# A change to a kernel

A Trainium2 kernel in raw Bass. Each change is traced through the code before it is run; then its result is given, and at the end why.

## The inputs

From the reference program:

~~~python
kernel_name = 'mk_xattn_ffn_d1_seqx_r4_0b6527'
~~~

The reference program's inputs, by name, type and shape:

~~~text
x: float32 [8, 512, 256]
ctx_1024: float32 [8, 512, 256]
L0_xattn_Wq: float32 [256, 256]
L0_xattn_bq: float32 [256]
L0_xattn_Wk: float32 [256, 256]
L0_xattn_bk: float32 [256]
L0_xattn_Wv: float32 [256, 256]
L0_xattn_bv: float32 [256]
L0_xattn_Wo: float32 [256, 256]
L0_xattn_bo: float32 [256]
L0_ffn_gate_w: float32 [8, 256]
L0_ffn_expert_bias: float32 [8]
L0_ffn_w_up: float32 [8, 1024, 256]
L0_ffn_w_down: float32 [8, 256, 1024]
~~~

## The kernel

This version passes the check below. Parts that the changes do not touch are left out, as marked.

~~~python
from contextlib import ExitStack
import numpy as np
import concourse.bass as bass
from concourse import mybir
F32 = mybir.dt.float32
F16 = mybir.dt.float16
I32 = mybir.dt.int32
ALU = mybir.AluOpType
ACT = mybir.ActivationFunctionType
AX = mybir.AxisListType
P = 128
BATCH, SEQ, D = 8, 512, 256
TOKENS = BATCH * SEQ
TILES = TOKENS // P
HC = D // P
HEADS, DK, BLOCK = 16, 16, 64
PAIRS = HEADS // 2
STRIPS = 4
NB = P // BLOCK
E, I, TOPK = 8, 1024, 2
IC = I // P
SUBS = 2
SLOTS = SUBS * P
SLOT_TILES = TOKENS * TOPK // SLOTS + E - 1
UNITS = SUBS * SLOT_TILES
WSTEPS = 4 * E
WCOLS = HC * I // 2
EXPERT_COLS = HC * I
X_SCALE = 2048.0
W_SCALE = 256.0
G_SCALE = 256.0
CTX_SCALE = 64.0
LN_EPS = 1e-5
GATE_EPS = 1e-6
VCOLS = 2 * DK + 1
C_ID, C_MASK, C_BQ, C_BK, C_BV, C_GATE, C_GATE_B, C_END = np.cumsum([0, P, 2, HC, HC, 2, HC * E, E]).tolist()
R_TRI, R_ONES, R_IOTA, R_DESC, R_GRP, R_P, R_STEP, R_PAD, R_END = np.cumsum(
# ... lines 38 to 53 left out
def program(nc, x, ctx_t, w_qk, w_vo, bo, weights, small, route_consts, out):
    es = ExitStack()
    with es:
        def sb(name, shape, dt=F32):
            return es.enter_context(nc.sbuf_tensor(name, shape, dt))
        def sem(name):
            return es.enter_context(nc.semaphore(name))
        xn_rows = nc.dram_tensor("xn_rows", [TOKENS, D], F32, kind="Internal").ap()
        y_rows = nc.dram_tensor("y_rows", [TOPK * TOKENS + 2 * SLOTS, D], F32, kind="Internal").ap()
# ... lines 63 to 71 left out
        ident = cst[:, C_ID:C_ID + P]
        bq_s, bk_s, bv_s = (cst[:, n:n + 2] for n in (C_BQ, C_BK, C_BV))
        gate_w = cst[:, C_GATE:C_GATE_B].rearrange("p (c e) -> p c e", c=HC)
        gate_bias = cst[:, C_GATE_B:C_END]
        AREA = 11500
        area = sb("area", [P, AREA])
        at = [0]
        def carve(cols, dt=F32):
            n = cols if dt != F16 else cols // 2
            v = area[:, at[0]:at[0] + n]
            at[0] += n
            assert at[0] <= AREA, at[0]
            return v if dt == F32 else v.bitcast(dt)
# ... lines 85 to 93 left out
        ctx = [carve(D).rearrange("p (c n) -> p c n", c=HC) for _ in range(2)]
        q_m = carve(HC * 2 * P).rearrange("p (c b h n) -> p c b h n", c=HC, b=NB, h=2)
        q_b = carve(HC * P).rearrange("p (c n) -> p c n", c=HC)
        k_bd = carve(HC * NB * STRIPS * BLOCK).rearrange("p (c b s k) -> p c b s k", c=HC, b=NB, s=STRIPS)
        v_x = [carve(PAIRS * NB * VCOLS).rearrange("p (s c b x) -> p s c b x", s=STRIPS, c=HC, b=NB) for _ in range(2)]
        prob = carve(PAIRS * P)
        prob_t_flat = carve(PAIRS * P)
        prob_t = prob_t_flat.rearrange("p (h n) -> p h n", h=PAIRS)
        wv_flat = prob_t_flat[:, 0:HC * D]
        wv_s = wv_flat.rearrange("p (c n) -> p c n", c=HC)
        o_n = carve(D).rearrange("p (b n) -> p b n", b=NB)
        o_t = carve(D).rearrange("p (h n) -> p h n", h=2)
        xn2 = carve(D)
        row_max = carve(PAIRS * NB)
        o_sum = carve(PAIRS * NB)
        stats1, stats2 = carve(6), carve(6)
        mv1, mv2 = [carve(2) for _ in range(2)], [carve(2) for _ in range(2)]
        ve1, ve2 = carve(1), carve(1)
        rs1, rs2 = [carve(1) for _ in range(2)], [carve(1) for _ in range(2)]
        at[0] = staging_at
        rc = carve(R_END)
        at[0] = staging_at + WCOLS
        def etv():
            return carve(E * TILES).rearrange("p (e t) -> p e t", e=E)
        lg_s, ex, eq, oh1, oh2, pos, base, tot, incl, mk, keep = (etv() for _ in range(11))
        lmax, lsum, lrec, m1, m2, i1, i2, den, drec = (carve(TILES) for _ in range(9))
        tiles_e, tin, tex = carve(E), carve(E), carve(E)
        pos_j = carve(TOPK * TILES)
        pos_i, tile_i, slot_i = (carve(TOPK * TILES).bitcast(I32) for _ in range(3))
        tile_f, slot_f = carve(TOPK * TILES, F16), carve(TOPK * TILES, F16)
        RG = 8
        count_rep = carve(RG * P, F16).rearrange("p (s g) -> p s g", g=RG)
        is_slot = [carve(RG * P, F16).rearrange("p (s g) -> p s g", g=RG) for _ in range(2)]
        is_tile = [carve(RG * UNITS, F16).rearrange("p (s g) -> p s g", g=RG) for _ in range(2)]
        tile_val = [carve(RG * 2 * UNITS, F16).rearrange("p (v s g) -> p v s g", g=RG, v=2) for _ in range(2)]
        ecmp = carve(SLOT_TILES * (E - 1)).rearrange("p (k e) -> p k e", e=E - 1)
        ecount = carve(SLOT_TILES)
        pair_f, pad_p, dest_f, wrap1, wrap2, tok_f = (carve(UNITS) for _ in range(6))
        at[0] = 0
        xg = [carve(SUBS * D).rearrange("p (u n) -> p u n", u=SUBS) for _ in range(2)]
        xt_hi, xt_lo = ([carve(HC * SLOTS, F16).rearrange("p (c n) -> p c n", c=HC) for _ in range(2)] for _ in range(2))
        GQ = 4
        g_s = [carve(512) for _ in range(GQ)]
        g_hi, g_lo = ([carve(IC * SLOTS, F16).rearrange("p (c n) -> p c n", c=IC) for _ in range(2)] for _ in range(2))
        y_s = [carve(SUBS * D) for _ in range(2)]
        gidx, didx = ([carve(SUBS).bitcast(I32) for _ in range(2)] for _ in range(2))
        CG = 2
        GROUPS = TILES // CG
        y_in = w_hi[:, :].bitcast(F32).rearrange("p (g j n) -> p g j n", g=GROUPS, j=TOPK)
        f_s, o_s = (w_lo[:, h * 2 * TILES * D:(h + 1) * 2 * TILES * D].bitcast(F32).rearrange("p (t n) -> p t n", t=TILES) for h in range(2))
        at[0] = 0
        c_st = [carve(CG * 6).rearrange("p (t n) -> p t n", t=CG) for _ in range(4)]
        c_mv = [carve(CG * 2).rearrange("p (t n) -> p t n", t=CG) for _ in range(4)]
        c_ve, c_rs, c_nm = (carve(TILES) for _ in range(3))
        neg_half, eps, warm = sb("neg_half", [P, CG]), sb("eps", [P, CG]), sb("warm", [P, 1])
        ps_a = es.enter_context(nc.psum_tensor("ps_a", [P, 4, 512], F32))
        ps_b = es.enter_context(nc.psum_tensor("ps_b", [P, 2, 512], F32))
        ps_c = es.enter_context(nc.psum_tensor("ps_c", [P, 2, 512], F32))
        ps_s = ps_a[:, 0:2, :].rearrange("p a (x s k) -> p (a x) s k", s=STRIPS, k=BLOCK)
        half_bank = lambda m, h: ps_c[:, m, h * 256:(h + 1) * 256].rearrange("p (c n) -> p c n", c=HC)
        ps_v = ps_a[:, 2, 0:D]
        ps_x2t = ps_a[:, 2, D:2 * D].rearrange("p (c n) -> p c n", c=HC)
        ps_wo, ps_lg = ps_a[:, 3, 0:D], ps_a[:, 3, D:D + E]
        ps_xt = ps_ot = half_bank(0, 0)
        ps_q, ps_k = half_bank(1, 0), half_bank(1, 1)
        ps_pt = ps_b[:, :, :].rearrange("p a (h n) -> p (a h) n", n=P)
        ps_o = ps_b[:, :, 0:4 * NB * VCOLS].rearrange("p a (y x) -> p a y x", x=VCOLS)
        ps_wo_last = ps_a[:, 0, 0:D]
        ps_h = ps_a
        ps_y = ps_b
        ps_x = ps_c
        small_in, qk_in, rest_in = sem("small_in"), sem("qk_in"), sem("rest_in")
        x_in = [sem(f"x_in{i}") for i in range(2)]
        ctx_in = [sem(f"ctx_in{i}") for i in range(2)]
        w_in = [sem(f"w_in{i}") for i in range(2)]
        xn2_out = [sem(f"xn2_out{i}") for i in range(2)]
        zeroed = sem("zeroed")
        st1, mv1_r, ve1_r, rs1_r, xn_r = (sem(n) for n in ("st1", "mv1_r", "ve1_r", "rs1_r", "xn_r"))
        st2, mv2_r, ve2_r, rs2_r, xn2_r = (sem(n) for n in ("st2", "mv2_r", "ve2_r", "rs2_r", "xn2_r"))
        bo_added, x1_r, xn2_added = sem("bo_added"), sem("x1_r"), sem("xn2_added")
        xt_ps, xt_r = sem("xt_ps"), sem("xt_r")
        wv_scaled, wv_hi_r, wv_lo_r, ctx_scaled, ctx_hi_r, ctx_lo_r = (
            sem(n) for n in ("wv_scaled", "wv_hi_r", "wv_lo_r", "ctx_scaled", "ctx_hi_r", "ctx_lo_r"))
        q_r, qb_r, k_ps, k_r, v_ps, v_r = (sem(n) for n in ("q_r", "qb_r", "k_ps", "k_r", "v_ps", "v_r"))
        s_ps, max_r, sub_r, p_r, pt_ps, pt_r = (sem(n) for n in ("s_ps", "max_r", "sub_r", "p_r", "pt_ps", "pt_r"))
        o_ps, osum_r, o_r, ot_ps, ot_r, wo_ps = (sem(n) for n in ("o_ps", "osum_r", "o_r", "ot_ps", "ot_r", "wo_ps"))
        x2t_ps, x2t_r, lg_ps, lg_r = (sem(n) for n in ("x2t_ps", "x2t_r", "lg_ps", "lg_r"))
        w_scaled, w_hi_r, w_lo_r = sem("w_scaled"), sem("w_hi_r"), sem("w_lo_r")
        def here(j, u, skew):
            return 2 * j + (u + skew), j + (u + skew) // 2, (u + skew) % 2
        def valid(t):
            return not isinstance(t, int) or 0 <= t < TILES
        FIRST, LAST = 6, TILES - 4
        def steps(eng, lo, step):
            for i in range(lo, FIRST):
                step(i // 2, i % 2)
            with eng.Fori(FIRST // 2, LAST // 2) as j:
                step(j, 0)
                step(j, 1)
            for i in range(LAST, TILES + 5):
                step(i // 2, i % 2)
        def last_out(t):
            return isinstance(t, int) and t == TILES - 1
        def since(eng, s, count):
            if not isinstance(count, int) or count > 0:
                eng.wait_ge(s, count)
        passed = {n: sem(f"passed_{n}") for n in ("dve", "pool")}
        def settled(eng):
            eng.sem_inc(passed["dve" if eng.engine == nc.vector.engine else "pool"], 1)
        block = es.enter_context(nc.Block())
        rt = sem("rt")
        rt_shifted, rt_exp, rt_mask = sem("rt_shifted"), sem("rt_exp"), sem("rt_mask")
        rt_cnt = sem("rt_cnt")
        rt_slot = sem("rt_slot")
        rt_grp = sem("rt_grp")
        rt_grp_used = sem("rt_grp_used")
        rt_pos = sem("rt_pos")
        rt_unit = sem("rt_unit")
        routed = sem("routed")
        gat = [sem(f"gat{i}") for i in range(2)]
        scat = [sem(f"scat{i}") for i in range(2)]
        gidx_r, didx_r = sem("gidx_r"), sem("didx_r")
        gt_ps, xh_r, xl_r, h_ps, g_r, gh_r, gl_r, y_ps, y_r = (
            sem(n) for n in ("gt_ps", "xh_r", "xl_r", "h_ps", "g_r", "gh_r", "gl_r", "y_ps", "y_r"))
        rc_in = sem("rc_in")
        power_r = sem("power_r")
        yin = [sem(f"yin{i}") for i in range(4)]
        outs = sem("outs")
        c_f0, c_f1, c_stats, c_mvr, c_ver, c_rsr, c_nmr, c_ap, c_out = (
            sem(n) for n in ("c_f0", "c_f1", "c_stats", "c_mvr", "c_ver", "c_rsr", "c_nmr", "c_ap", "c_out"))
        MOE_FIRST, MOE_LAST = 4, 36
        def moe_steps(eng, lo, step):
            for k in range(lo, MOE_FIRST):
                step(k // 2, k % 2)
            with eng.Fori(MOE_FIRST // 2, MOE_LAST // 2) as j:
                step(j, 0)
                step(j, 1)
            for k in range(MOE_LAST, SLOT_TILES + 1):
                step(k // 2, k % 2)
        def moe_valid(k):
            return not isinstance(k, int) or 0 <= k < SLOT_TILES
        def group_steps(eng, step, last=GROUPS):
            for g in range(4):
                step(g, 0, g)
            with eng.Fori(1, last // 4) as j:
                for u in range(4):
                    step(4 * j + u, j, u)
            for g in range(last, GROUPS + 4):
                step(g, g // 4, g % 4)
        def group_valid(g):
            return not isinstance(g, int) or 0 <= g < GROUPS
        @block.sync
        def _(sp):
            def step(j, u):
                t, half, b = here(j, u, 3)
                if valid(t):
                    since(sp, x_in[b], 16 * half)
                    sp.dma_start(resid[:, bass.ds(t, 1), :], x[bass.ds(t, 1)].rearrange("a p d -> p a d")).then_inc(x_in[b], 16)
                t, half, b = here(j, u, 1)
                if valid(t):
                    since(sp, v_ps, t - 1)
                    sp.dma_start(ctx[b], ctx_t[bass.ds(t, 1)].rearrange("a p c n -> p (a c) n")).then_inc(ctx_in[b], 16)
                t, half, b = here(j, u, 1)
                if valid(t):
                    since(sp, w_lo_r, t - 1)
                    sp.dma_start(staging[b], weights[bass.ds(t, 1)].rearrange("a p n -> p (a n)")).then_inc(w_in[b], 16)
                t, half, b = here(j, u, -3)
                if valid(t):
                    sp.wait_ge(xn2_r, t + 1)
                    sp.dma_start(xn_rows[bass.ds(t * P, P), :], xn2).then_inc(xn2_out[b], 16)
                if isinstance(j, int) and 2 * j + u == TILES:
                    sp.wait_ge(w_lo_r, WSTEPS)
                    sp.dma_start(rc, route_consts).then_inc(rc_in, 16)
            for i in range(-3, 0):
                step(i // 2, i % 2)
            steps(sp, 0, step)
            sp.wait_ge(scat[0], 16 * SUBS * ((SLOT_TILES + 1) // 2))
            sp.wait_ge(scat[1], 16 * SUBS * (SLOT_TILES // 2))
            sp.wait_ge(y_ps, SLOT_TILES)
            y_two = y_rows[0:TOPK * TOKENS, :].rearrange("(j g t p) d -> g j p t d", j=TOPK, t=CG, p=P)
            out_g = out.rearrange("(g t) p d -> g p t d", t=CG)
            def load(g, u):
                for c in range(TOPK):
                    sp.dma_start(y_in[:, bass.ds(g, 1), c].rearrange("p a (t d) -> p (a t) d", t=CG),
                                 y_two[bass.ds(g, 1), c].rearrange("a p t d -> p (a t) d")).then_inc(yin[u], 16)
            for g in range(4):
                load(g, g)
            def group(g, j, u):
                if not isinstance(g, int) or g < GROUPS - 4:
                    sp.wait_ge(yin[u], 16 * TOPK * (j + 1))
                    load(g + 4, u)
                g = g - 4
                if group_valid(g):
                    sp.wait_ge(c_out, g + 1)
                    sp.dma_start(out_g[bass.ds(g, 1)].rearrange("a p t d -> p (a t) d"), o_s[:, bass.ds(CG * g, CG), :]).then_inc(outs, 16)
            group_steps(sp, group, GROUPS - 4)
            sp.wait_ge(outs, 16 * GROUPS)
        @block.tensor
        def _(pe):
            pe.wait_ge(small_in, 16)
            pe.wait_ge(zeroed, 4)
            def step(j, u):
                t, half, b = here(j, u, 1)
                if valid(t):
                    pe.wait_ge(xn_r, t + 1)
                    since(pe, ot_r, 2 * (t - 3))
                    for c in range(HC):
                        mm = pe.transpose(ps_xt[:, c, :], xn[:, c * P:(c + 1) * P], ident)
                    mm.then_inc(xt_ps, 1)
                t, half, b = here(j, u, 0)
                if valid(t):
                    pe.wait_ge(q_r, t + 1)
                    pe.wait_ge(k_r, STRIPS * (t + 1))
                    since(pe, sub_r, t)
                    for c in range(HC):
                        for n in range(NB):
                            mm = pe.matmul(ps_s[:, c * NB + n, :, :].rearrange("p s k -> p (s k)"),
                                           q_m[:, c, n].rearrange("p h q -> p (h q)"),
                                           k_bd[:, c, n].rearrange("p s k -> p (s k)"), start=True, stop=True)
                    mm.then_inc(s_ps, 1)
                t, half, b = here(j, u, -1)
                if valid(t):
                    pe.wait_ge(p_r, t + 1)
                    since(pe, o_r, 4 * t)
                    for h in range(PAIRS):
                        mm = pe.transpose(ps_pt[:, h, :], prob[:, h * P:(h + 1) * P], ident)
                    mm.then_inc(pt_ps, 1)
                t, half, b = here(j, u, 1)
                if valid(t):
                    if isinstance(t, int) and t == 0:
                        pe.wait_ge(qk_in, 16)
                    pe.wait_ge(xt_r, t + 1)
                    since(pe, qb_r, t)
                    since(pe, k_r, STRIPS * t)
                    for c in range(HC):
                        for k in range(HC):
                            mm = pe.matmul(ps_q[:, c, :], wq_s[:, k, c * P:(c + 1) * P], xn_t[:, k, :],
                                           start=(k == 0), stop=(k == HC - 1))
                    pe.wait_ge(ctx_in[b], 16 * (half + 1))
                    for c in range(HC):
                        for k in range(HC):
                            mm = pe.matmul(ps_k[:, c, :], wk_s[:, k, c * P:(c + 1) * P], ctx[b][:, k, :],
                                           start=(k == 0), stop=(k == HC - 1))
                    mm.then_inc(k_ps, 1)
                t, half, b = here(j, u, -2)
                if valid(t):
                    pe.wait_ge(o_r, 4 * (t + 1))
                    for n in range(NB):
                        mm = pe.transpose(ps_ot[:, n, :], o_n[:, n, :], ident)
                    mm.then_inc(ot_ps, 1)
                t, half, b = here(j, u, -1)
                if valid(t):
                    pe.wait_ge(pt_r, t + 1)
                    pe.wait_ge(v_r, 2 * (t + 1))
                    for h in range(PAIRS):
                        mm = pe.matmul(ps_o[:, h // 4, (h % 4) * NB:(h % 4 + 1) * NB, :], prob_t[:, h, :],
                                       v_x[b][:, h // HC, h % HC, :, :], start=True, stop=True)
                    mm.then_inc(o_ps, 1)
                def rows_for_gate():
                    t, half, b = here(j, u, -3)
                    if valid(t):
                        pe.wait_ge(xn2_r, t + 1)
                        since(pe, x2t_r, t)
                        since(pe, v_r, 2 * (min(t + 3, TILES) if isinstance(t, int) else t + 3))
                        for c in range(HC):
                            mm = pe.transpose(ps_x2t[:, c, :], xn2[:, c * P:(c + 1) * P], ident)
                        mm.then_inc(x2t_ps, 1)
                if not last_out(here(j, u, -2)[0]):
                    rows_for_gate()
                t, half, b = here(j, u, 0)
                if valid(t):
                    pe.wait_ge(ctx_lo_r, t + 1)
                    since(pe, v_r, 2 * t)
                    n = 0
                    for k in range(HC):
                        for c, w in ((ctx_hi, wv_hi), (ctx_hi, wv_lo), (ctx_lo, wv_hi)):
                            mm = pe.matmul(ps_v, c[:, k, :], w[:, k, :], start=(n == 0), stop=(n == 3 * HC - 1))
                            n += 1
                    mm.then_inc(v_ps, 1)
                t, half, b = here(j, u, -2)
                if valid(t):
                    pe.wait_ge(ot_r, 2 * (t + 1))
                    if last_out(t):
                        pe.wait_ge(sub_r, TILES)
                    else:
                        since(pe, x1_r, t)
                        since(pe, lg_r, t - 1)
                    for h in range(2):
                        mm = pe.matmul(ps_wo_last if last_out(t) else ps_wo, o_t[:, h, :], wo_s[:, h, :], start=(h == 0), stop=(h == 1))
                    mm.then_inc(wo_ps, 1)
                if last_out(t):
                    rows_for_gate()
                t, half, b = here(j, u, -3)
                if valid(t):
                    pe.wait_ge(x2t_r, t + 1)
                    pe.wait_ge(x1_r, t + 1)
                    since(pe, lg_r, t)
                    for k in range(HC):
# ... lines 392 to 414 left out
            def transpose_rows(k, half, b):
                pe.wait_ge(gat[b], 16 * SUBS * (half + 1))
                since(pe, xl_r, k - 1)
                for c in range(HC):
                    for v in range(SUBS):
                        at = c * SLOTS + v * P
                        mm = pe.transpose(ps_x[:, b, at:at + P], xg[b][:, v, c * P:(c + 1) * P], ident)
                mm.then_inc(gt_ps, 1)
            def expert_of(k):
                e = pe.value_load(slot_expert[0:1, bass.ds(k, 1)], min_val=0, max_val=E - 1)
                return pe.snap(e * (2 * EXPERT_COLS))
# ... lines 426 to 440 left out
            def down(k, b, first):
                since(pe, y_r, k - 1)
                pe.wait_ge(gl_r, GQ * (k + 1))
                for v in range(SUBS):
                    n = 0
                    for ic in range(IC):
                        for g, w in ((g_hi, w_hi), (g_lo, w_hi), (g_hi, w_lo)):
                            mm = pe.matmul(ps_y[:, b, v * D:(v + 1) * D], g[b][:, ic, v * P:(v + 1) * P],
                                           w[:, bass.ds(first + (EXPERT_COLS + ic * D), D)],
                                           start=(n == 0), stop=(n == 3 * IC - 1))
                            n += 1
                mm.then_inc(y_ps, 1)
            def moe(j, u):
                k, half, b = here(j, u, 2)
                if moe_valid(k):
                    transpose_rows(k, half, b)
                k, half, b = here(j, u, 1)
                if moe_valid(k):
                    up(k, b, expert_of(k))
                k, half, b = here(j, u, 0)
                if moe_valid(k):
                    down(k, b, expert_of(k))
# ... lines 463 to 466 left out
        def _(dve):
            dve.memset(v_x[0], 0.0).then_inc(zeroed, 1)
            dve.memset(v_x[1], 0.0).then_inc(zeroed, 1)
            dve.memset(k_bd.rearrange("p c b s k -> p (c b s k)"), 0.0).then_inc(zeroed, 1)
            dve.wait_ge(zeroed, 3)
            for b in range(2):
                for n in range(NB):
                    r = slice(n * BLOCK, (n + 1) * BLOCK)
                    ins = dve.memset(v_x[b][r, :, :, n, 2 * DK:VCOLS].rearrange("p s c x -> p (s c) x"), 1.0)
            ins.then_inc(zeroed, 1)
            def step(j, u):
# ... lines 478 to 482 left out
                    dve.wait_ge(bo_added, t + 1)
                    r = resid[:, bass.ds(t, 1), :].rearrange("p a d -> p (a d)")
                    dve.tensor_tensor(r, ps_wo_last if last_out(t) else ps_wo, r, ALU.add).then_inc(x1_r, 1)
                t, half, b = here(j, u, 3)
                if valid(t):
                    since(dve, mv1_r, t)
                    dve.wait_ge(x_in[b], 16 * (half + 1))
                    settled(dve)
                    dve.bn_stats(stats1, resid[:, bass.ds(t, 1), :].rearrange("p a d -> p (a d)")).then_inc(st1, 1)
                t, half, b = here(j, u, -4)
                if valid(t):
                    dve.wait_ge(lg_ps, t + 1)
                    dve.tensor_tensor(logits[:, :, bass.ds(t, 1)], ps_lg.unsqueeze(2), gate_bias.unsqueeze(2), ALU.add).then_inc(lg_r, 1)
                t, half, b = here(j, u, -3)
                if valid(t):
                    since(dve, mv2_r, t)
                    dve.wait_ge(x1_r, t + 1)
                    settled(dve)
                    dve.bn_stats(stats2, resid[:, bass.ds(t, 1), :].rearrange("p a d -> p (a d)")).then_inc(st2, 1)
                t, half, b = here(j, u, 3)
                if valid(t):
                    since(dve, ve1_r, t - 1)
                    since(dve, xn_r, t - 1)
                    dve.wait_ge(st1, t + 1)
                    settled(dve)
                    dve.bn_aggr(mv1[b], stats1).then_inc(mv1_r, 1)
                t, half, b = here(j, u, -3)
                if valid(t):
                    since(dve, ve2_r, t - 1)
                    since(dve, xn2_r, t - 1)
                    dve.wait_ge(st2, t + 1)
                    settled(dve)
                    dve.bn_aggr(mv2[b], stats2).then_inc(mv2_r, 1)
                t, half, b = here(j, u, 0)
                if valid(t):
                    since(dve, sub_r, t)
                    dve.wait_ge(s_ps, t + 1)
                    dve.tensor_reduce(row_max.rearrange("p (x s) -> p x s", s=STRIPS), ps_s, AX.X, ALU.max).then_inc(max_r, 1)
                t, half, b = here(j, u, 0)
                if valid(t):
                    dve.wait_ge(max_r, t + 1)
                    since(dve, pt_ps, t)
                    dve.tensor_tensor(prob.rearrange("p (s x k) -> p x s k", s=STRIPS, k=BLOCK), ps_s,
                                      row_max.rearrange("p (x s) -> p x s", s=STRIPS).unsqueeze(3).to_broadcast([P, HC * NB, STRIPS, BLOCK]),
                                      ALU.subtract).then_inc(sub_r, 1)
                t, half, b = here(j, u, 2)
                if valid(t):
                    dve.wait_ge(rs1_r, t + 1)
                    since(dve, xt_ps, t)
                    dve.tensor_scalar(xn, resid[:, bass.ds(t, 1), :].rearrange("p a d -> p (a d)"), mv1[b][:, 0:1], rs1[b],
                                      ALU.subtract, ALU.mult).then_inc(xn_r, 1)
                t, half, b = here(j, u, -3)
                if valid(t):
                    dve.wait_ge(rs2_r, t + 1)
                    since(dve, xn2_out[1 - b], 16 * (half + b))
                    since(dve, x2t_ps, t)
                    since(dve, xn2_added, t)
                    dve.tensor_scalar(xn2, resid[:, bass.ds(t, 1), :].rearrange("p a d -> p (a d)"), mv2[b][:, 0:1], rs2[b],
                                      ALU.subtract, ALU.mult).then_inc(xn2_r, 1)
                t, half, b = here(j, u, 1)
                if valid(t):
                    dve.wait_ge(k_ps, t + 1)
                    since(dve, q_r, t)
                    dve.tensor_tensor(q_b, ps_q, bq_s.unsqueeze(2).to_broadcast([P, HC, P]), ALU.add).then_inc(qb_r, 1)
                    for s in range(STRIPS):
                        r = slice(32 * s, 32 * s + 32)
                        dve.tensor_tensor(k_bd[r, :, :, s, :], ps_k[r].rearrange("p c (b k) -> p c b k", b=NB),
                                          bk_s[r].unsqueeze(2).unsqueeze(3).to_broadcast([32, HC, NB, BLOCK]), ALU.add).then_inc(k_r, 1)
                t, half, b = here(j, u, -1)
                if valid(t):
                    dve.wait_ge(o_ps, t + 1)
                    since(dve, ot_ps, t)
                    since(dve, o_r, 4 * t)
                    dve.reciprocal(o_sum.rearrange("p (a y) -> p a y", a=2), ps_o[:, :, :, 2 * DK]).then_inc(osum_r, 1)
                    dve.wait_ge(osum_r, t + 1)
                    for h in range(2):
                        r = slice(h * BLOCK, (h + 1) * BLOCK)
                        for m in range(NB):
                            dve.tensor_tensor(o_n[r, m, :].rearrange("p (a y d) -> p a y d", a=2, d=DK),
                                              ps_o[r].rearrange("p a (y b) x -> p a y b x", b=NB)[:, :, :, m, h * DK:(h + 1) * DK],
                                              o_sum[r].rearrange("p (a y b) -> p a y b", a=2, b=NB)[:, :, :, m:m + 1].to_broadcast([BLOCK, 2, 4, DK]),
                                              ALU.mult).then_inc(o_r, 1)
            for i in range(-3, -1):
                step(i // 2, i % 2)
            dve.wait_ge(small_in, 16)
            step(-1, 1)
            dve.wait_ge(wv_hi_r, 1)
            dve.tensor_tensor(wv_lo, wv_s, wv_hi, ALU.subtract).then_inc(wv_lo_r, 1)
            steps(dve, 0, step)
            n = [0]
            def link(ins):
                n[0] += 1
                ins.then_inc(rt, 1)
                dve.wait_ge(rt, n[0])
            def over_e(v):
                return v.rearrange("p e t -> p t e")
            def per_t(v):
                return v.unsqueeze(1).to_broadcast([P, E, TILES])
            dve.wait_ge(lg_r, TILES)
            dve.wait_ge(ot_r, 2 * TILES)
            dve.wait_ge(x2t_r, TILES)
            dve.wait_ge(xn2_added, TILES)
            dve.wait_ge(w_lo_r, WSTEPS)
            dve.wait_ge(wo_ps, TILES)
            for b in range(2):
                dve.wait_ge(xn2_out[b], 16 * TILES // 2)
            dve.wait_ge(rc_in, 16)
            desc = rc[:, R_DESC:R_DESC + E * TILES].rearrange("p (e t) -> p e t", e=E)
            link(dve.tensor_copy(count_rep, rc[:, R_IOTA:R_IOTA + P].unsqueeze(2).to_broadcast([P, P, RG])))
            link(dve.memset(keep, 1.0))
            link(dve.memset(keep[:, :, 0:1], 0.0))
            link(dve.tensor_reduce(lmax, over_e(logits[:, :, :]), AX.X, ALU.max))
            dve.tensor_tensor(lg_s, logits[:, :, :], per_t(lmax), ALU.subtract).then_inc(rt_shifted, 1)
            dve.wait_ge(rt_exp, 1)
            link(dve.tensor_reduce(lsum, over_e(ex), AX.X, ALU.add))
            link(dve.reciprocal(lrec, lsum))
            link(dve.tensor_tensor(ex, ex, per_t(lrec), ALU.mult))
            for m, i, oh in ((m1, i1, oh1), (m2, i2, oh2)):
                link(dve.tensor_reduce(m, over_e(ex), AX.X, ALU.max))
                link(dve.tensor_tensor(eq, ex, per_t(m), ALU.is_equal))
                link(dve.tensor_tensor(eq, eq, desc, ALU.mult))
                link(dve.tensor_reduce(i, over_e(eq), AX.X, ALU.max))
                link(dve.tensor_tensor(oh, desc, per_t(i), ALU.is_equal))
                if m is m1:
                    link(dve.scalar_tensor_tensor(ex, oh, -4.0, ex, ALU.mult, ALU.add))
            dve.tensor_tensor(mk, oh1, oh2, ALU.add).then_inc(rt_mask, 1)
            link(dve.scalar_tensor_tensor(den, m1, GATE_EPS, m2, ALU.add, ALU.add))
            link(dve.reciprocal(drec, den))
            link(dve.tensor_tensor(mix_w[:, 0, :], m1, drec, ALU.mult))
# ... lines 612 to 632 left out
            for c in range(TOPK * TILES // RG):
                g = slice(c * RG, (c + 1) * RG)
                if c >= 2:
                    dve.wait_ge(rt_grp, c - 1)
# ... lines 637 to 659 left out
            def moe(j, u):
# ... lines 661 to 669 left out
                if moe_valid(k):
                    since(dve, y_ps, k - 1)
                    for q in range(GQ):
                        c = slice(q * IC // GQ, (q + 1) * IC // GQ)
                        src = g_s[q].rearrange("p (c n) -> p c n", n=SLOTS)
                        dve.wait_ge(g_r, GQ * k + 1 + q)
# ... lines 676 to 686 left out
                                             c_rs[:, bass.ds(CG * at_g, CG)].unsqueeze(2), ALU.mult, ALU.mult).then_inc(c_nmr, 1)
                if group_valid(g):
                    for r in range(CG):
                        t = CG * g + r
                        dve.wait_ge(c_f0, t + 1)
                        dve.scalar_tensor_tensor(f_s[:, bass.ds(t, 1), :].rearrange("p a d -> p (a d)"),
                                                 y_in[:, bass.ds(g, 1), 1, r * D:(r + 1) * D].rearrange("p a d -> p (a d)"),
                                                 mix_w[:, 1, bass.ds(t, 1)],
                                                 f_s[:, bass.ds(t, 1), :].rearrange("p a d -> p (a d)"), ALU.mult, ALU.add).then_inc(c_f1, 1)
                    for r in range(CG):
                        t = CG * g + r
                        since(dve, c_mvr, CG * (g - 3))
                        dve.wait_ge(c_f1, t + 1)
                        settled(dve)
                        dve.bn_stats(c_st[u][:, r, :],
                                     f_s[:, bass.ds(t, 1), :].rearrange("p a d -> p (a d)")).then_inc(c_stats, 1)
                at_g = g - 1
                if group_valid(at_g):
                    since(dve, c_nmr, at_g - 1)
                    for r in range(CG):
                        dve.wait_ge(c_stats, CG * at_g + r + 1)
                        settled(dve)
                        dve.bn_aggr(c_mv[(u - 1) % 4][:, r, :], c_st[(u - 1) % 4][:, r, :]).then_inc(c_mvr, 1)
            group_steps(dve, group)
        @block.scalar
        def _(act):
            act.dma_start(cst[:, :], small).then_inc(small_in, 16)
            act.dma_start(w_qk_s, w_qk).then_inc(qk_in, 16)
            act.dma_start(wv_flat, w_vo[:, 0:HC * D]).then_inc(rest_in, 16)
            act.dma_start(wo_flat, w_vo[:, HC * D:2 * HC * D]).then_inc(rest_in, 16)
            act.dma_start(bo_s, bo).then_inc(rest_in, 16)
            act.wait_ge(small_in, 16)
            act.wait_ge(zeroed, 4)
            def step(j, u):
                t, half, b = here(j, u, 1)
                if valid(t):
                    act.wait_ge(xt_ps, t + 1)
                    since(act, k_ps, t)
                    since(act, lg_ps, t - 4)
                    act.activation(xn_t, ps_xt, ACT.Copy).then_inc(xt_r, 1)
                t, half, b = here(j, u, 0)
                if valid(t):
                    act.wait_ge(ctx_in[b], 16 * (half + 1))
                    act.wait_ge(k_ps, t + 1)
                    act.activation(ctx[b], ctx[b], ACT.Copy, scale=CTX_SCALE).then_inc(ctx_scaled, 1)
                t, half, b = here(j, u, 0)
                if valid(t):
                    act.wait_ge(w_in[b], 16 * (half + 1))
                    act.activation(staging[b], staging[b], ACT.Copy, scale=W_SCALE).then_inc(w_scaled, 1)
                t, half, b = here(j, u, -1)
                if valid(t):
                    act.wait_ge(pt_ps, t + 1)
                    since(act, o_ps, t)
                    act.activation(prob_t, ps_pt, ACT.Copy).then_inc(pt_r, 1)
                t, half, b = here(j, u, 0)
                if valid(t):
                    act.wait_ge(ctx_scaled, t + 1)
                    since(act, v_ps, t)
                    since(act, ctx_lo_r, t)
                    act.activation(ctx_hi, ctx[b], ACT.Copy).then_inc(ctx_hi_r, 1)
                t, half, b = here(j, u, 0)
                if valid(t):
                    act.wait_ge(w_scaled, t + 1)
                    act.activation(w_hi[:, bass.ds(t * WCOLS, WCOLS)], staging[b], ACT.Copy).then_inc(w_hi_r, 1)
                t, half, b = here(j, u, 0)
                if valid(t):
                    act.wait_ge(sub_r, t + 1)
                    act.activation(prob, prob, ACT.Exp, scale=DK ** -0.5).then_inc(p_r, 1)
                t, half, b = here(j, u, -2)
                if valid(t):
                    act.wait_ge(ot_ps, t + 1)
                    since(act, wo_ps, t)
                    for h in range(2):
                        act.activation(o_t[:, h, :].rearrange("p (b q) -> p b q", b=NB), ps_ot[:, :, h * BLOCK:(h + 1) * BLOCK],
                                       ACT.Identity, bias=bv_s[:, h:h + 1]).then_inc(ot_r, 1)
                t, half, b = here(j, u, -3)
                if valid(t):
                    act.wait_ge(x2t_ps, t + 1)
                    if valid(t + 3):
                        act.wait_ge(v_ps, t + 4)
                    since(act, lg_ps, t)
                    act.activation(xn2_t, ps_x2t, ACT.Copy).then_inc(x2t_r, 1)
                t, half, b = here(j, u, 0)
                if valid(t):
                    act.wait_ge(v_ps, t + 1)
                    since(act, o_ps, t - 1)
                    for n in range(NB):
                        r = slice(n * BLOCK, (n + 1) * BLOCK)
                        act.activation(v_x[b][r, :, :, n, 0:2 * DK],
                                       ps_v[r].rearrange("p (c s d) -> p s c d", c=HC, s=STRIPS),
                                       ACT.Copy, scale=1.0 / (CTX_SCALE * W_SCALE)).then_inc(v_r, 1)
            step(-1, 1)
            act.wait_ge(rest_in, 48)
            act.activation(wv_s, wv_s, ACT.Copy, scale=W_SCALE).then_inc(wv_scaled, 1)
            act.wait_ge(wv_scaled, 1)
            act.activation(wv_hi, wv_s, ACT.Copy).then_inc(wv_hi_r, 1)
            act.wait_ge(wv_lo_r, 1)
            steps(act, 0, step)
            act.wait_ge(rt_shifted, 1)
            act.activation(ex, lg_s, ACT.Exp).then_inc(rt_exp, 1)
            for c in range(TOPK * TILES // RG):
                act.wait_ge(rt_unit, c + 1)
                if c >= 2:
                    act.wait_ge(rt_grp_used, c - 1)
                act.activation(tile_val[c % 2][:, 1], is_tile[c % 2], ACT.Copy, scale=rc[:, R_P:R_P + 1]).then_inc(rt_pos, 1)
            act.activation(warm[:, :], eps[:, 0:1], ACT.Gelu)
            act.wait_ge(routed, 1)
            def moe(j, u):
                k, half, b = here(j, u, 1)
                if moe_valid(k):
                    for q in range(GQ):
                        act.wait_ge(h_ps, GQ * k + 1 + q)
                        since(act, gl_r, GQ * (k - 1) + 1 + q)
                        act.activation(g_s[q], ps_h[:, q, :], ACT.Gelu, scale=1.0 / (X_SCALE * W_SCALE)).then_inc(g_r, 1)
                k, half, b = here(j, u, 0)
                if moe_valid(k):
                    act.wait_ge(y_ps, k + 1)
                    since(act, scat[b], 16 * SUBS * half)
                    act.activation(y_s[b], ps_y[:, b, :], ACT.Copy, scale=1.0 / (G_SCALE * W_SCALE)).then_inc(y_r, 1)
            moe(-1, 1)
            moe_steps(act, 0, moe)
            def group(g, j, u):
                if group_valid(g):
                    act.wait_ge(yin[u], 16 * TOPK * (j + 1))
                    for r in range(CG):
                        t = CG * g + r
                        act.activation(f_s[:, bass.ds(t, 1), :].rearrange("p a d -> p (a d)"),
                                       y_in[:, bass.ds(g, 1), 0, r * D:(r + 1) * D].rearrange("p a d -> p (a d)"),
                                       ACT.Copy, scale=mix_w[:, 0, bass.ds(t, 1)]).then_inc(c_f0, 1)
                g = g - 3
                if group_valid(g):
                    act.wait_ge(c_nmr, g + 1)
                    for r in range(CG):
                        t = CG * g + r
                        act.activation(o_s[:, bass.ds(t, 1), :].rearrange("p a d -> p (a d)"),
                                       f_s[:, bass.ds(t, 1), :].rearrange("p a d -> p (a d)"),
                                       ACT.Identity, bias=c_nm[:, bass.ds(t, 1)], scale=c_rs[:, bass.ds(t, 1)]).then_inc(c_ap, 1)
            group_steps(act, group)
        @block.gpsimd
        def _(pool):
# ... lines 827 to 829 left out
            def rstd(t, mv, ve, ve_r, rs, rs_r):
                pool.tensor_tensor(ve, mv[:, 1:2], eps[:, 0:1], ALU.add).then_inc(ve_r, 1)
                pool.wait_ge(ve_r, t + 1)
                pool.tensor_tensor(rs, ve, neg_half[:, 0:1], ALU.pow).then_inc(rs_r, 1)
            def step(j, u):
# ... lines 835 to 854 left out
                if valid(t):
                    pool.wait_ge(ctx_hi_r, t + 1)
                    since(pool, v_ps, t)
                    pool.tensor_tensor(ctx_lo, ctx[b], ctx_hi, ALU.subtract).then_inc(ctx_lo_r, 1)
                t, half, b = here(j, u, 1)
                if valid(t):
                    if isinstance(t, int) and t == 0:
                        pool.wait_ge(small_in, 16)
                    pool.wait_ge(qb_r, t + 1)
                    since(pool, s_ps, t)
                    pool.tensor_tensor(q_m.rearrange("p c b h q -> p (c b) h q"),
                                       q_b.rearrange("p c (b q) -> p (c b) q", b=NB).unsqueeze(2).to_broadcast([P, HC * NB, 2, BLOCK]),
                                       cst[:, C_MASK:C_MASK + 2].unsqueeze(1).unsqueeze(3).to_broadcast([P, HC * NB, 2, BLOCK]),
                                       ALU.mult).then_inc(q_r, 1)
                t, half, b = here(j, u, 0)
                if valid(t):
# ... lines 871 to 929 left out
def kernel(x, ctx_1024, L0_xattn_Wq, L0_xattn_bq, L0_xattn_Wk, L0_xattn_bk, L0_xattn_Wv, L0_xattn_bv, L0_xattn_Wo, L0_xattn_bo,
# ... lines 931 to 933 left out
    rows = lambda w: np.asarray(w).reshape(HC, P, -1).transpose(1, 0, 2)
    heads = (HC, STRIPS, 2, DK)
    up = np.asarray(L0_ffn_w_up).transpose(0, 2, 1).reshape(E, HC, P, I)
    down = np.asarray(L0_ffn_w_down).transpose(0, 2, 1).reshape(E, 2, IC // 2, P, D).transpose(0, 1, 3, 2, 4).reshape(E, 2, P, WCOLS)
# ... lines 938 to 954 left out
    args = [nc.dram_tensor(n, a.shape, mybir.dt.from_np(a.dtype), kind="ExternalInput").ap() for n, a in arrays.items()]
    out = nc.dram_tensor("out", (TILES, P, D), F32, kind="ExternalOutput").ap()
# ... lines 957 to 960 left out
~~~

## The check

Each version is built for the chip and then run in the instruction-level simulator with its race detector on. The run must end, and the outputs must be finite and agree with the reference within bounds. A version can fail by a data race, a semaphore race, a deadlock, NaN or inf, wrong values, a read of memory that it has not written, or a refusal by the build. The simulator fills memory that was never written with NaN and refuses most reads of bytes that still belong to an earlier tile.

## Change 1, to the kernel above

~~~diff
--- before.py
+++ after.py
@@ -174,7 +174,7 @@
         xt_ps, xt_r = sem("xt_ps"), sem("xt_r")
         wv_scaled, wv_hi_r, wv_lo_r, ctx_scaled, ctx_hi_r, ctx_lo_r = (
             sem(n) for n in ("wv_scaled", "wv_hi_r", "wv_lo_r", "ctx_scaled", "ctx_hi_r", "ctx_lo_r"))
-        q_r, qb_r, k_ps, k_r, v_ps, v_r = (sem(n) for n in ("q_r", "qb_r", "k_ps", "k_r", "v_ps", "v_r"))
+        q_r, qb_r, k_ps, k_r, k_last_r, v_ps, v_r = (sem(n) for n in ("q_r", "qb_r", "k_ps", "k_r", "k_last_r", "v_ps", "v_r"))
         s_ps, max_r, sub_r, p_r, pt_ps, pt_r = (sem(n) for n in ("s_ps", "max_r", "sub_r", "p_r", "pt_ps", "pt_r"))
         o_ps, osum_r, o_r, ot_ps, ot_r, wo_ps = (sem(n) for n in ("o_ps", "osum_r", "o_r", "ot_ps", "ot_r", "wo_ps"))
         x2t_ps, x2t_r, lg_ps, lg_r = (sem(n) for n in ("x2t_ps", "x2t_r", "lg_ps", "lg_r"))
@@ -303,7 +303,8 @@
                 t, half, b = here(j, u, 0)
                 if valid(t):
                     pe.wait_ge(q_r, t + 1)
-                    pe.wait_ge(k_r, STRIPS * (t + 1))
+                    pe.wait_ge(k_r, (STRIPS - 1) * (t + 1))
+                    pe.wait_ge(k_last_r, HC * (t + 1))
                     since(pe, sub_r, t)
                     for c in range(HC):
                         for n in range(NB):
@@ -324,7 +325,8 @@
                         pe.wait_ge(qk_in, 16)
                     pe.wait_ge(xt_r, t + 1)
                     since(pe, qb_r, t)
-                    since(pe, k_r, STRIPS * t)
+                    since(pe, k_r, (STRIPS - 1) * t)
+                    since(pe, k_last_r, HC * t)
                     for c in range(HC):
                         for k in range(HC):
                             mm = pe.matmul(ps_q[:, c, :], wq_s[:, k, c * P:(c + 1) * P], xn_t[:, k, :],
@@ -544,7 +546,7 @@
                     dve.wait_ge(k_ps, t + 1)
                     since(dve, q_r, t)
                     dve.tensor_tensor(q_b, ps_q, bq_s.unsqueeze(2).to_broadcast([P, HC, P]), ALU.add).then_inc(qb_r, 1)
-                    for s in range(STRIPS):
+                    for s in range(STRIPS - 1):
                         r = slice(32 * s, 32 * s + 32)
                         dve.tensor_tensor(k_bd[r, :, :, s, :], ps_k[r].rearrange("p c (b k) -> p c b k", b=NB),
                                           bk_s[r].unsqueeze(2).unsqueeze(3).to_broadcast([32, HC, NB, BLOCK]), ALU.add).then_inc(k_r, 1)
@@ -748,6 +750,14 @@
                 if valid(t):
                     act.wait_ge(w_scaled, t + 1)
                     act.activation(w_hi[:, bass.ds(t * WCOLS, WCOLS)], staging[b], ACT.Copy).then_inc(w_hi_r, 1)
+                t, half, b = here(j, u, 1)
+                if valid(t):
+                    act.wait_ge(k_ps, t + 1)
+                    since(act, s_ps, t)
+                    r = slice(32 * (STRIPS - 1), P)
+                    for c in range(HC):
+                        act.activation(k_bd[r, c, :, STRIPS - 1, :], ps_k[r, c, :].rearrange("p (b k) -> p b k", b=NB),
+                                       ACT.Identity, bias=bk_s[r, c:c + 1]).then_inc(k_last_r, 1)
                 t, half, b = here(j, u, 0)
                 if valid(t):
                     act.wait_ge(sub_r, t + 1)
~~~

### Trace

1. The diff, hunk by hunk.
- Hunk 1 declares a new semaphore `k_last_r`.
- Hunk 2, PE score block: `k_r` is now awaited at `(STRIPS - 1) * (t + 1)`, and `k_last_r` at `HC * (t + 1)`. It guards the reads of `k_bd`.
- Hunk 3, PE q/k projection: `since(pe, k_r, 3t)` and `since(pe, k_last_r, 2t)`. It guards the writes of `ps_q` and `ps_k`.
- Hunk 4, DVE: the `k_bd` loop covers strips 0 to 2, so `k_r` gains 3 per tile.
- Hunk 5, ACT: a new block at skew 1 waits on `k_ps` and `s_ps`, reads `ps_k[96:128, c, :]`, writes `k_bd[96:128, c, :, 3, :]` and increments `k_last_r` twice per tile.

2. Counts. `STRIPS = 4`, `HC = 2`. DVE gives `k_r` 3 per tile and ACT gives `k_last_r` 2 per tile. The scores of tile 0 wait for 3 and 2, tile 15 for 48 and 32, tile 31 for 96 and 64. The projection of tile 1 waits for 3 and 2, tile 31 for 93 and 62. Each semaphore has one incrementing engine, the ScalarE and VectorE queues are strict FIFO, and every awaited value falls on a tile boundary. No wait can be met by the wrong increments.

3. Does ACT cover every tile? `step(-1, 1)` has index -1, so skew 1 gives t = 0. `steps(act, 0, step)` runs i = 0 to 36, which gives t = 1 to 31 as valid values. Inside the `Fori`, i runs 6 to 27 and t runs 7 to 28. All 32 tiles are written once, and `k_last_r` ends at 64.

4. Operands. `ps_k[r, c, :]` is [32, 128] and becomes [32, 2, 64]; `k_bd[r, c, :, 3, :]` is [32, 2, 64]. The bias `bk_s[r, c:c + 1]` is a [32, 1] SBUF pointer on the same partitions 96 to 127. ScalarE may read PSUM and write SBUF, and 96 is a quadrant start. Identity of in + bias equals the add that DVE did. `bk_s` lives in `cst`, and ACT runs `act.wait_ge(small_in, 16)` before its first step. The zero fill of `k_bd` is ordered by `act.wait_ge(zeroed, 4)`. The values come out as before.

5. Can the new waits deadlock? In ACT step i the new block is for t = i + 1 and waits `k_ps >= i + 2` and `s_ps >= i + 1`. PE step i issues scores(i), the `pt` transposes (i - 1), then q/k(i + 1).
- Scores(i) needs `k_last_r >= 2(i + 1)`, which ACT step i - 1 delivers.
- `pt`(i - 1) needs `p_r >= i`, from the Exp of ACT step i - 1.
- q/k(i + 1) needs `xt_r >= i + 2`, from the first block of ACT step i, ahead of the new block.
- The Exp of step i, now behind the new block, needs `sub_r >= i + 1`. PE uses `p_r >= i + 1` only in step i + 1, after q/k(i + 1).
- DVE step i issues the subtract before its k block, and nothing in front of PE's q/k(i + 1) needs a later ACT block.
- Prologue: the new block of `step(-1, 1)` waits `k_ps >= 1`, which needs `qk_in`, `xt_r >= 1` and `ctx_in[0]`. It delays `wv_hi_r`, which DVE awaits only after its own `step(-1, 1)`; `xn_r >= 1` comes from DVE step -2.
The printed lines close no cycle.

6. `k_bd` in SBUF. ACT's write for tile t against the PE scores of t - 1: `since(act, s_ps, t)` closes it, since `s_ps` sits on the last matmul and matmuls complete in program order. The scores of t against ACT's write: `pe.wait_ge(k_last_r, HC * (t + 1))`. DVE writes partitions 0 to 95 and ACT 96 to 127, so the two engines' bytes are disjoint.

7. PE against ACT on `ps_k`. ACT reads after `act.wait_ge(k_ps, t + 1)`, and `k_ps` is incremented by the last k matmul, behind the q matmuls. The next projection waits `since(pe, k_last_r, HC * t)` before its first `ps_q` matmul. Both directions are ordered by these two lines.

8. DVE against ACT in PSUM. `ps_q, ps_k = half_bank(1, 0), half_bank(1, 1)` puts both in `ps_c[:, 1, :]`: one 2 KiB bank, `ps_q` in columns 0 to 255 and `ps_k` in 256 to 511. The Trainium skill, page "PSUM — Partial Sum Buffer", states that two engines on one bank × quadrant at once collide, read against read and disjoint columns included, while different quadrants of one bank run clean. The three DVE strip reads cover partitions 0 to 31, 32 to 63 and 64 to 95, and ACT covers 96 to 127; those pairs share no quadrant.

9. The remaining DVE reader of that bank in `step` is `dve.tensor_tensor(q_b, ps_q, ...).then_inc(qb_r, 1)`, which reads all 128 partitions, quadrant 3 among them. Is it ordered against ACT's read of `ps_k[96:128]` for the same tile?
- DVE waits `k_ps >= t + 1` and `since(dve, q_r, t)`. `q_r` comes from Pool's `q_m` of tile t - 1, which says nothing of ACT's read for tile t.
- ACT waits `k_ps >= t + 1` and `s_ps >= t`. It has no wait on `qb_r` or `k_r`. `s_ps >= t` implies `qb_r >= t`, that is tile t - 1 only.
- Tile 0: both `since` calls vanish at count 0. ACT's earlier work in `step(-1, 1)` is the `xn_t` copy, which precedes `k_ps = 1`. DVE's earlier blocks in its `step(-1, 1)` concern tiles 1 and 2. The single increment `k_ps = 1` releases both readers.
- Tile 16: ACT's earlier waits in step 15 are `xt_ps`, `k_ps`, `lg_ps`, `ctx_in`, `w_in`, `ctx_scaled`, `pt_ps`, `o_ps`, `v_ps`, `ctx_lo_r` and `w_scaled`. In the printed lines none reaches `qb_r >= 17`; the first PE instructions that imply it are scores(16), after ACT's own `k_last_r`.
- Tile 31 has the same two waits on each side.
Before the change DVE alone read this bank. Now ScalarE and VectorE read bank 1 of `ps_c`, quadrant 3, with no semaphore path in either direction.

10. Other places. Part of Pool's `step` and the head of DVE's `step` are left out; the finding in step 9 rests on the printed waits of the two blocks. ACT's neighbours, the `w_hi` copy and the Exp on `prob`, touch neither `k_bd` nor `ps_c` bank 1. `ps_xt` and `ps_ot` are in bank 0. No SBUF or PSUM is added, and one more semaphore is small against the 256 on the core, of which some are reserved. Hunk 4 removes one instruction and no wait.

11. Weighing. Counts, coverage, operands, the `k_bd` ordering and deadlock all close. One fault stands: the unordered pair of PSUM reads in step 9, present on every tile and first met at tile 0 in the prologue. Quadrant granularity saves the strip reads but not the full-height read of `ps_q`. The doubt is whether the race detector reports a read against a read at disjoint columns; the Trainium skill does not say how the simulator treats it, though it counts the pair as a collision on the chip. The forecast is a PSUM bank conflict between DVE's read of `ps_q` and ACT's read of `ps_k[96:128]`.

Verdict before the run: it fails with a data race (chance of passing: 24 in 100).

### Result

The version failed with a data race.

~~~text
PsumBankConflict: PSUM bank conflict (core 0): Activation READ(ps_c) and the earlier DVE READ(ps_c) both use PSUM bank 7, partitions 96-127, and nothing orders them: the earlier instruction is DVE instruction #16 and engine Activation is only synchronized with DVE instructions through #12.
Prior Instruction I-4401 : DVE TensorTensor wait:S[k_ps]>=1 out=[dt.float32@area_set+6144:[[11500, 128], [1, 256]]] in=[dt.float32@ps_c_set+512:[[1024, 128], [1, 256]], dt.float32@cst_set+130:[[160, 128], [1, 2], [0, 128]]] op=AluOpType.add  update:S[qb_r]++1
Current Instruction I-5881 : ACT Activation wait:S[k_ps]>=1 out=[dt.float32@area_set+1110592:[[11500, 32], [256, 2], [1, 64]]] in=[dt.float32@ps_c_set+99072:[[1024, 32], [1, 128]], dt.float32@cst_set+15492:[[160, 32], [1, 1]], 1, 0] func=ActivationFunctionType.Identity  update:S[k_last_r]++1
~~~

## Trying a fix

Step 9 found it: DVE's `q_b` add reading `ps_q` (I-4401) and Activation's `ps_k` read (I-5881) share bank 7, partitions 96-127, both released by `k_ps` >= 1. ACT must wait for `qb_r` >= t + 1, which the add itself increments.

~~~diff
--- before.py
+++ after.py
@@ -755,4 +755,5 @@
                     act.wait_ge(k_ps, t + 1)
                     since(act, s_ps, t)
+                    act.wait_ge(qb_r, t + 1)
                     r = slice(32 * (STRIPS - 1), P)
                     for c in range(HC):
~~~

The wait puts ACT's two reads of tile t behind DVE's full-height read; DVE's next `ps_q` read follows a projection that awaits `k_last_r`. The strip reads stay in other quadrants. The risk is a cycle: ACT step i now waits for DVE's add of tile i + 1. The printed waits ahead of that add need only ACT work in front of the new block, but the left-out Pool blocks could hide a dependency. A pass is likely. Chance of passing: 88 in 100.

The patched version passed the check.

The run confirms that the wait orders the pair and that no cycle arises in the simulator, the left-out Pool blocks included; the patched version was not run on a chip. The patch cures the fault and keeps the fourth strip on ACT. It gives up the overlap of ACT's strip with the `q_b` add, and holds ACT's later blocks behind that add; the three DVE strip reads may still overlap ACT's strip.

## Why change 1 failed

The rule comes from the Trainium skill, page "PSUM — Partial Sum Buffer": PSUM has to be guarded by bank × quadrant, not by address. Before the change, the `ps_q` and `ps_k` reads were both VectorE's, and the page's collision is between two engines, so no semaphore between these two reads was needed. By that page, such reads that overlap on a chip raise a `PSUM_COLLISION` error and mostly return wrong data; neither version was run on a chip.

The trace in hindsight. Step 9 decided it, with the shared bank and the quadrant rule from step 8, which also cleared the strip reads. Both hold. The result settles the doubt of step 11: the detector reports a read against a read at disjoint columns. Step 5's deadlock check rested partly on left-out Pool and DVE blocks, and the added wait leaned on them again.

To carry over. When part of a PSUM evacuation moves to a second engine, list every instruction of any other engine that touches the same bank, other half-bank views included, and check each one that shares a 32-partition quadrant for a semaphore path. A common wait on the matmul's semaphore orders neither reader against the other.
